# A change to a kernel

A Trainium2 kernel in raw Bass. Each change is traced through the code before it is run; then its result is given, and at the end why.

## The inputs

From the reference program:

~~~python
kernel_name = 'mk_decoder_preln_d1_seqx_r8_e9bd60'
~~~

The reference program's inputs, by name, type and shape:

~~~text
x: float32 [16, 56, 512]
ctx_4096: float32 [16, 1500, 512]
L0_attn_wq: float32 [512, 512]
L0_attn_wk: float32 [512, 128]
L0_attn_wv: float32 [512, 128]
L0_attn_wo: float32 [512, 512]
L0_xattn_Wq_d: float32 [512, 64]
L0_xattn_W_qk: float32 [64, 512]
L0_xattn_Wkv_d: float32 [512, 32]
L0_xattn_Wv_u: float32 [32, 512]
L0_ffn_gate: float32 [8, 16]
L0_ffn_kernel: float32 [512, 512]
L0_ffn_bias: float32 [512]
L0_ffn_lora_A: float32 [16, 32, 512]
L0_ffn_lora_B: float32 [16, 512, 32]
L0_ffn_lora_A_shared: float32 [32, 512]
L0_ffn_lora_B_shared: float32 [512, 32]
~~~

## The kernel

This version passes the check below. Parts that the changes do not touch are left out, as marked.

~~~python
from contextlib import ExitStack
import concourse.bass as bass
from concourse import mybir
F32 = mybir.dt.float32
F32R = mybir.dt.float32r
ALU = mybir.AluOpType
ACT = mybir.ActivationFunctionType
AX = mybir.AxisListType
B, S, D = 16, 56, 512
PAIRS = B // 2
SLOT = 64
CH = D // 128
G, R, HD = 8, 4, 16
H, L = 16, 32
LQ = D // 8
NK = 1500
KT = NK // 4
KC = 125
KG = KT // KC
HN = H * S
HALF = HN // 2
ROWT = HN // 128
KP = NK // 3
PIECES = ROWT * 3
RANK, NL = 32, 16
EPS = 1e-5
NEG = -1e30
PR = 8
STB = 2
MXB = 3
GROUPS = 2 * KG
# ... lines 32 to 69 stand in the diff
        for name in LAST_STEPS.get(g, []):
# ... lines 71 to 85 stand in the diff
DVE_HALVES = [(B - 2, 1), (B - 1, 0)]
PE_HALF = (B - 1, 1)
def pool_adds(b, half):
    return ADDS * (b * 2 + half - sum(h < (b, half) for h in DVE_HALVES + [PE_HALF]))
def dve_adds(b, half):
# ... lines 91 to 97 stand in the diff
    with ExitStack() as stack:
        def sb(name, shape, dt=F32):
            return stack.enter_context(nc.sbuf_tensor(name, shape, dt))
        def bank(name):
            return stack.enter_context(nc.psum_tensor(name, [128, 512], F32))
        def sem(name):
            return stack.enter_context(nc.semaphore(name))
        ctx_sb = sb("ctx_sb", [128, 2, CH, NK])
        wq_sb = sb("wq_sb", [128, CH, D])
        wk_sb = sb("wk_sb", [128, CH, 128])
        wv_sb = sb("wv_sb", [128, CH, 128])
        wo_sb = sb("wo_sb", [128, R, D])
        wqd_sb = sb("wqd_sb", [128, CH, LQ])
        wkv_sb = sb("wkv_sb", [128, CH, L])
        wqk_sb = sb("wqk_sb", [128, H * L])
        wvu_sb = sb("wvu_sb", [128, D])
        kern_sb = sb("kern_sb", [128, CH, D])
        a_sb = sb("a_sb", [128, CH, 2 * RANK])
        b_sb = sb("b_sb", [96, D])
        c_st = sb("c_st", [98, 4, NK], F32R)
        c_nat = sb("c_nat", [KC, 4, KG, 128])
# ... lines 119 to 121 left out
        acc = sb("acc", [KC, 2, H, 128])
        ox = sb("ox", [128, H, 2, S])
        p1 = sb("p1", [128, R * G, SLOT])
# ... lines 125 to 128 left out
        x3 = sb("x3", [128, D])
        x3n = sb("x3n", [128, D])
        xnt = sb("xnt", [128, CH, 128])
        qt = sb("qt", [128, R, 128])
        khat = sb("khat", [128, 2, G // 2, S])
# ... lines 134 to 140 stand in the diff
        m_t = sb("m_t", [2 * ROWT, 128])
        den = sb("den", [128, 512])
        r_den = sb("r_den", [128, H])
        y_t = sb("y_t", [128, H // 4, 128])
        ax_t = sb("ax_t", [96, 128])
# ... lines 146 to 150 left out
        ones = sb("ones", [128, L])
# ... lines 152 to 157 left out
        g8 = sb("g8", [128, PAIRS])
# ... lines 159 to 164 left out
        mx_ps = [bank(f"mx_ps{n}") for n in range(MXB)]
        pv_ps = bank("pv_ps")
        mi_ps = [bank(f"mi_ps{n}") for n in range(2)]
# ... lines 168 to 181 left out
        cst_in = [sem(f"cst_in{n}") for n in range(4)]
# ... lines 183 to 190 left out
        ln = [sem("ln0"), sem("ln1"), sem("ln2")]
# ... lines 192 to 212 left out
        v_sb = sem("v_sb")
        q1_sb = sem("q1_sb")
        s1_sb = sem("s1_sb")
# ... lines 216 to 224 left out
        a_f = sem("a_f")
        a_hi = sem("a_hi")
        a_lo = sem("a_lo")
        ct_sb = sem("ct_sb")
        mt_sb = sem("mt_sb")
# ... lines 230 to 234 left out
        f2_sb = sem("f2_sb")
        def step_bank(name, n):
            if n == PAIRS - 1 and name in ("DN", "DT"):
                return mx_ps[int(name == "DT")]
            if n == 0 and name in ("Ah", "A"):
# ... lines 240 to 245 stand in the diff
            dma(q_st[dst:dst + L, 0, :, t * 4 * S:(t + 1) * 4 * S].bitcast(F32),
                q_hl[t * L:(t + 1) * L, part, :, :].bitcast(F32)).then_inc(q_in[0][t], 16)
        def spread_m(dma, b):
            for part in range(2):
                dma(q_st[96 + part:97 + part, b // 2 % 2, b % 2, :].bitcast(F32)
                    .rearrange("a (j p) -> a j p", p=128),
                    m_t[part * ROWT:(part + 1) * ROWT, :]).then_inc(m_in[b % 2], 16)
        def st_bank(unit):
            if unit >= (B - 1) * 24:
                return [*st_ps, *mx_ps[1:]][unit % 4]
            return st_ps[unit % STB]
        def lora_bank(q):
            return [*st_ps, *mx_ps, pv_ps][q % 6]
        block = stack.enter_context(nc.Block())
        def run_bodies(body):
            for i in range(PAIRS + 1):
                body(i)
        @block.sync
        def _(sp):
            dma = sp.dma_start
            def load_x(n):
                if n >= 2:
                    sp.wait_ge(ln[1], 4 * (n - 2) + 1)
                dma(x_sb[:, n % 2, :], x[n].rearrange("b s d -> (b s) d")).then_inc(x_in[n % 2], 16)
            def load_ctx(b):
                if b >= 2:
                    sp.wait_ge(ps["A"], b - 1)
                dma(ctx_sb[:, b % 2, :, :],
                    ctx_t[b].rearrange("(p c) k -> p c k", c=CH)).then_inc(ctx_in[b % 2], 16)
            def load_ab(n):
                dma(a_sb[:, :, 0:RANK],
                    a_eff[n].rearrange("(c p) r -> p c r", p=128)).then_inc(ab_in, 16)
                dma(b_sb[0:RANK, :], b_eff[n]).then_inc(ab_in, 16)
            def spread_ct(b):
                for part, dst in ((0, 0), (1, L), (0, 2 * L)):
                    if dst == 0:
                        sp.wait_ge(a_hi, b + 1)
                    if dst == L:
# ... lines 284 to 290 stand in the diff
                for t in blocks:
                    for part, dst in ((0, 0), (0, L), (1, 2 * L)):
                        dma(q_st[dst:dst + L, n % 2, :, t * 4 * S:(t + 1) * 4 * S].bitcast(F32),
                            q_hl[t * L:(t + 1) * L, part, :, :].bitcast(F32)).then_inc(q_in[n % 2][t], 16)
            def store_y(n):
                sp.wait_ge(f2_sb, n + 1)
                for h in range(2):
                    dma(out[n, h], x3n[h * SLOT:h * SLOT + S, :]).then_inc(y_out, 16)
            load_x(0)
            dma(wk_sb[:, :, :], wk.rearrange("(c p) n -> p c n", p=128)).then_inc(w_k, 16)
            for c in range(2):
                dma(wq_sb[:, 2 * c:2 * c + 2, :], wq[c * 256:(c + 1) * 256, :].rearrange("(c p) n -> p c n", p=128))\
                    .then_inc(w_q, 16)
            dma(wv_sb[:, :, :], wv.rearrange("(c p) n -> p c n", p=128)).then_inc(w_v, 16)
            dma(wkv_sb[:, :, :], wkv_d.rearrange("(p c) n -> p c n", c=CH)).then_inc(w_latent, 16)
            load_ctx(0)
            dma(g8[:, :], gate_t).then_inc(raw_in, 16)
            a_rows, b_rows = (w.rearrange("n (e f) r -> (n e) (f r)", e=8) for w in (lora_a, lora_b))
            dma(lora_raw[0], a_rows).then_inc(raw_in, 16)
            dma(lora_raw[1], b_rows[:, 0:1536]).then_inc(raw_in, 16)
            dma(lora_raw[2], b_rows[:, 1536:2048]).then_inc(raw_in, 16)
            dma(wo_sb[:, :, :], wo.rearrange("(r p) n -> p r n", p=128)).then_inc(w_out, 16)
            load_ctx(1)
            load_x(1)
            dma(wqd_sb[:, :, :], wq_d.rearrange("(c p) n -> p c n", p=128)).then_inc(w_cross, 16)
            for half in range(2):
                dma(wqk_sb[half * LQ:(half + 1) * LQ, :], w_qk).then_inc(w_cross, 16)
            for t in range(4):
                dma(wvu_sb[t * L:(t + 1) * L, :], wv_u).then_inc(w_cross, 16)
            spread_ct(0)
            sp.wait_ge(qh_hi, 1)
            for t in range(2):
                spread_first_q(dma, 0, 0, t)
            sp.wait_ge(qh_lo, 1)
            spread_first_q(dma, 1, 2 * L, 0)
            for t in range(2, 4):
                spread_first_q(dma, 0, 0, t)
            spread_first_q(dma, 1, 2 * L, 2)
            sp.wait_ge(lora_ps, 4)
            dma(kern_sb[:, :, :], kern.rearrange("(c p) n -> p c n", p=128)).then_inc(w_ffn, 16)
            sp.wait_ge(pool_c, PADS_MADE)
            dma(a_sb[:, :, RANK:2 * RANK], lora_as.rearrange("(c p) r -> p c r", p=128)).then_inc(w_ffn, 16)
            dma(b_sb[RANK:2 * RANK, :], lora_bs).then_inc(w_ffn, 16)
# ... lines 334 to 341 stand in the diff
                        if name == "A":
                            spread_ct(n)
# ... lines 344 to 350 stand in the diff
                                spread_q((n + 1) // 2, (2, 3))
                        elif name == "Y":
                            load_ab(n)
                        elif name == "H":
                            spread_q(n, (0, 1))
                        elif name == "F2":
                            store_y(n)
                if i == 0:
                    sp.wait_ge(eff_out, 32)
            run_bodies(body)
            sp.wait_ge(y_out, 32 * PAIRS + 16)
        @block.tensor
        def _(pe):
            mm = pe.matmul
            def four_transposes(bank_, src):
                for c in range(4):
                    last = pe.transpose(bank_[:, c * 128:(c + 1) * 128], src[:, c * 128:(c + 1) * 128], ident[:, :])
                return last
# ... lines 369 to 372 left out
            def queries(o, heads, n):
                for r in heads:
                    for c in range(CH):
                        last = mm(rows_of(o[:, r * 128:(r + 1) * 128], n), wq_sb[:, c, r * 128:(r + 1) * 128],
                                  rows_of(xnt[:, c, :], n), start=(c == 0), stop=(c == CH - 1))
                return last
            def latents(o, slot, chunks):
                for c in chunks:
                    for t in range(4):
                        last = mm(o[t * L:(t + 1) * L, 0:KT], wkv_sb[:, c, :],
                                  ctx_sb[:, slot, c, t * KT:(t + 1) * KT], start=(c == 0), stop=(c == CH - 1))
                return last
            def fill(count, bank_=mx_ps[MXB - 1]):
                for _ in range(count):
                    mm(bank_[:, 0:128], ident[:, :], ident[:, :], start=True, stop=True)
            def step(name, n, i=0, g=0):
                if name == "M":
                    for p in n:
                        maxima(2 * i + g // GROUPS, p)
                if n == PAIRS - 1 and name in LAST_FILL:
                    fill(LAST_FILL[name])
                if name == "WA":
                    pe.wait_ge(q1_sb, n + 1)
                    pe.wait_ge(k_sb, 2 * n + 2)
                if name == "WB":
                    pe.wait_ge(s1_sb, 4 * n + 2)
                if name not in BANK:
                    return
                o = step_bank(name, n)
                slot = n % 2
                if name == "T1":
                    pe.wait_ge(ln[0], 3 * n + 3)
# ... lines 405 to 420 stand in the diff
                    last = queries(o, (2, 3), n)
                elif name in ("SA", "SB"):
                    for j in range(2):
                        r = 2 * (name == "SB") + j
                        for half in range(2):
                            rows = slice(half * 64, (half + 1) * 64)
                            for b in range(2):
                                last = mm(mi_ps[half][b * SLOT:(b + 1) * SLOT, j * 4 * S:(j + 1) * 4 * S],
                                          qt[rows, r, b * SLOT:(b + 1) * SLOT],
                                          khat[rows, b, :, :].rearrange("p g k -> p (g k)"), start=True, stop=True)
# ... lines 431 to 441 stand in the diff
                elif name == "O1":
                    pe.wait_ge(pt_sb, 4 * n + 4)
                    for b in range(2):
                        for g in range(G // 2):
                            last = mm(o[g * 32:(g + 1) * 32, b * 256:(b + 1) * 256], vhat[:, b, g, :],
                                      p1t[:, g, :, b * SLOT:(b + 1) * SLOT], start=True, stop=True)
                elif name == "Wh":
                    pe.wait_ge(o1_sb, n + 1)
                    for r in range(R // 2):
                        mm(o[:, :], qt[:, r, :], wo_sb[:, r, :], start=(r == 0), stop=False)
                    return
                elif name == "W1":
                    for r in range(R // 2, R):
                        last = mm(o[:, :], qt[:, r, :], wo_sb[:, r, :], start=False, stop=(r == R - 1))
                elif name == "T2":
                    pe.wait_ge(ln[1], 4 * n + 4)
                    last = four_transposes(o, xn)
                elif name == "CQ":
                    pe.wait_ge(t2_sb, n + 1)
                    for c in range(CH // 2):
                        for half in range(2):
                            k = half * (CH // 2) + c
                            last = mm(rows_of(o[half * LQ:(half + 1) * LQ, 0:128], n), wqd_sb[:, k, :],
# ... lines 465 to 470 stand in the diff
                        for t in range(4):
                            head = 4 * t + j
                            last = mm(o[t * L:(t + 1) * L, j * 2 * S:(j + 1) * 2 * S],
                                      wqk_sb[:, head * L:(head + 1) * L],
                                      cqt[:, :].rearrange("p (b s) -> p b s", b=2)[:, :, 0:S], start=True, stop=True)
# ... lines 476 to 481 stand in the diff
                elif name == "A":
                    last = latents(o, slot, (2, 3))
                elif name == "CT":
# ... lines 485 to 501 stand in the diff
                        pe.wait_ge(f2_sb, n)
                    pe.wait_ge(ox_sb, 4 * n + 4)
                    for h in range(H):
                        t, q = h % 4, h // 4
                        last = mm(o[t * 32:(t + 1) * 32, q * 2 * S:(q + 1) * 2 * S], wvu_sb[:, h * L:(h + 1) * L],
                                  ox[:, h, :, :].rearrange("p b s -> p (b s)"), start=True, stop=True)
                elif name == "DN" and n == PAIRS - 1:
                    pe.wait_ge(acc_done, pool_adds(B, 0))
                    pe.wait_ge(acc_dve, dve_adds(B, 0))
                    for b, heads in ((0, H), (1, H // 2)):
                        for t in range(4):
                            cells = o[t * L:(t + 1) * L, :].rearrange("p (q b s) -> p q b s", q=4, b=2)
                            last = mm(cells[:, 0:heads // 4, b, 0:S], ones[0:KC, :],
                                      acc[:, slot, t:heads:4, b * SLOT:b * SLOT + S], start=True, stop=True)
                elif name == "DN":
                    pe.wait_ge(yu_sb, n + 1)
                    pe.wait_ge(acc_done, pool_adds(2 * n + 2, 0))
                    for t in range(4):
                        last = mm(o[t * L:(t + 1) * L, :], ones[0:KC, :], acc[:, slot, t:H:4, :], start=True, stop=True)
                elif name == "DT":
                    pe.wait_ge(dn_sb, n + 1)
                    last = four_transposes(o, den)
                elif name == "YT":
                    pe.wait_ge(r_sb, n + 1)
                    pe.wait_ge(yu_sb, n + 1)
# ... lines 527 to 533 stand in the diff
                    pe.wait_ge(t3_sb, n + 1)
                    pe.wait_ge(ab_in, 32 * (n + 1))
                    for c in range(CH):
                        last = mm(rows_of(o[0:2 * RANK, 0:128], n), a_sb[:, c, :], rows_of(xnt[:, c, :], n),
                                  start=(c == 0), stop=(c == CH - 1))
                elif name == "Fh":
                    if 2 * n + 3 < B:
                        pe.wait_ge(mt_sb, 2 * n + 4)
                    for c in range(CH // 2):
                        mm(o[:, :], xnt[:, c, :], kern_sb[:, c, :], start=(c == 0), stop=False)
                    return
                elif name == "F2":
                    for c in range(CH // 2, CH):
                        mm(o[:, :], xnt[:, c, :], kern_sb[:, c, :], start=False, stop=False)
                    pe.wait_ge(f1_sb, n + 1)
                    last = mm(o[:, :], ax_t[:, :], b_sb[:, :], start=False, stop=True)
                last.then_inc(ps[name], 1)
            def scores(b, g, t):
# ... lines 552 to 555 left out
                if b == B - 1 and g == 0 and t == 2:
                    pe.wait_ge(red_done, B * PIECES)
# ... lines 558 to 564 left out
            def sums(b, g):
                half, k = g // KG, g % KG
                pe.wait_ge(exp_done, b * 24 + g * 4 + 4)
                if g == 0:
                    pe.wait_ge(ct_sb, b + 1)
                if k == 0 and b * 2 + half:
                    pe.wait_ge(ox_sb, b * 2 + half)
                for t in range(4):
                    unit = b * 24 + g * 4 + t
                    last = mm(pv_ps[t * L:(t + 1) * L, 0:HALF], c_nat[:, b % 4, k, t * L:(t + 1) * L],
                              p_ring[:, unit % PR, :], start=(k == 0), stop=(k == KG - 1))
                last.then_inc(pv_done, 1)
            def last_counts(b, g):
                half, k = g // KG, g % KG
                pe.wait_ge(exp_done, b * 24 + g * 4 + 4)
                if k == 0:
                    pe.wait_ge(red_done, B * PIECES)
                for u in range(4):
                    ring = p_ring[:, (b * 24 + g * 4 + u) % PR, :].rearrange("p (q t s) -> p t q s", q=2, t=4)
                    for t in range(4):
                        cells = mx_ps[0][t * L:(t + 1) * L, :].rearrange("p (q b s) -> p q b s", q=4, b=2)
                        mm(cells[:, half * 2:half * 2 + 2, 1, 0:S], ones[0:KC, :], ring[:, t, :, :],
                           start=(k == 0 and u == 0), stop=(k == KG - 1 and u == 3))
            def maxima(b, p):
                j, k = p // 3, p % 3
                if p == 0:
                    pe.wait_ge(cst_in[b % 4], 16 * 12 * (b // 4 + 1))
                if b % 2 == 0 and k == 0:
                    for t in Q_BLOCKS.get(j, ()):
                        pe.wait_ge(q_in[b // 2 % 2][t], 16 * 3 * (b // 4 + 1))
                if b * PIECES + p >= MXB:
                    pe.wait_ge(red_done, b * PIECES + p - MXB + 1)
                mm(mx_ps[(b * PIECES + p) % MXB][:, 0:KP], q_st[0:96, b // 2 % 2, b % 2, j * 128:(j + 1) * 128],
                   c_st[0:96, b % 4, k * KP:(k + 1) * KP], start=True, stop=True).then_inc(mx_done, 1)
            def lora_factors(since, until):
                pe.wait_ge(gk_done, 1)
                for q in range(since, until):
                    if q >= 6:
                        pe.wait_ge(lora_sb, q - 5)
                    part, k = (q // 4, q % 4) if q < 7 else (2, 0)
                    mm(lora_bank(q)[0:64, :], gkron[:, :, :].rearrange("p i e -> p (i e)"),
                       lora_raw[part][:, k * 512:(k + 1) * 512], start=True, stop=True)\
                        .then_inc(lora_ps, 1)
            pe.wait_ge(pool_c, IDENT_MADE)
            fill(10, mx_ps[0])
            step("T1", 0)
            fill(2, mx_ps[0])
            pe.wait_ge(w_k, 16)
            step("K", 0)
# ... lines 614 to 622 left out
            pe.wait_ge(s1_sb, 4)
# ... lines 624 to 634 left out
            pe.wait_ge(a_lo, 1)
# ... lines 636 to 646 left out
            def body(i):
                for g in range(2 * GROUPS):
                    part, gg = g // GROUPS, g % GROUPS
# ... lines 650 to 652 left out
                    for t in range(4):
# ... lines 654 to 659 left out
                        if t == 1 and 0 <= bl < B:
                            sums(bl, gl)
                    for name, n in steps_of(i, g):
                        if name in ("Ah", "A") and n == 1:
# ... lines 664 to 670 left out
        def _(act):
            def copy(dst, src, scale=1.0):
                return act.activation(dst, src, ACT.Copy, scale=scale)
            def normalise(which, n, src, dst):
                act.wait_ge(ln_shift[which], n + 1)
# ... lines 676 to 688 stand in the diff
                elif name == "N2":
                    normalise(2, n, x3[:, :], x3n[:, :])
                if name == "XC":
                    act.wait_ge(ln[1], 4 * n + 4)
                    if n + 2 >= PAIRS:
                        act.wait_ge(f2_sb, n)
                    copy(x3[:, :], x2_sb[:, n % 2, :]).then_inc(x3_base, 1)
                    return
                if name not in ("T1", "VC", "Q1", "P0", "P1", "P2", "P3", "SE0", "SE1", "O1", "T2", "CQ", "H", "A",
                                "CT", "MT", "Y", "DN", "T3", "F1"):
                    return
                if name in ("SE0", "SE1"):
# ... lines 701 to 703 left out
                    act.activation(rows, rows, ACT.Exp).then_inc(soft_e, 1)
                    return
                name = "V" if name == "VC" else name
                o = step_bank(name, n)
                act.wait_ge(ps[name], n + 1)
# ... lines 709 to 717 stand in the diff
                    copy(qt[:, :, :].rearrange("p r s -> p (r s)"), o[:, :], scale=float(HD) ** -0.5)\
                        .then_inc(q1_sb, 1)
                elif name[0] == "P":
                    copy(p1t[:, :, int(name[1]), :], o[:, :].rearrange("p (g s) -> p g s", g=4)).then_inc(pt_sb, 1)
                elif name == "O1":
                    copy(qt[:, :, :].rearrange("p r (b s) -> p b r s", b=2),
                         o[:, :].rearrange("p (b r s) -> p b r s", b=2, r=R)).then_inc(o1_sb, 1)
                elif name == "T2":
                    copy(xnt[:, :, :].rearrange("p c s -> p (c s)"), o[:, :]).then_inc(t2_sb, 1)
                elif name == "CQ":
                    copy(cqt[:, :], o[:, 0:128]).then_inc(cq_sb, 1)
                elif name == "H":
                    if n >= 2:
                        act.wait_ge(st_done, 24 * (2 * n - 2))
                    if n:
                        for s in q_in[(n - 1) % 2]:
                            act.wait_ge(s, 16 * 3 * ((n - 1) // 2 + 1))
                    copy(q_hl[:, 0, :, :].rearrange("p b (j s) -> p b j s", s=S),
# ... lines 736 to 750 stand in the diff
                elif name == "Y":
                    copy(y_t[:, :, :].rearrange("p q (b s) -> p q b s", b=2)[:, :, :, 0:S],
                         o[:, 0:448].rearrange("p (q b s) -> p q b s", q=4, b=2)).then_inc(yu_sb, 1)
                elif name == "DN":
                    copy(den[:, :].rearrange("p (q b s) -> p q b s", q=4, b=2)[:, :, :, 0:S],
                         o[:, :].rearrange("p (q b s) -> p q b s", q=4, b=2)[:, :, :, 0:S]).then_inc(dn_sb, 1)
                elif name == "T3":
                    copy(xnt[:, :, :].rearrange("p c s -> p (c s)"), o[:, :]).then_inc(t3_sb, 1)
                elif name == "F1":
                    copy(ax_t[0:2 * RANK, :], o[0:2 * RANK, 0:128]).then_inc(f1_sb, 1)
            def exponential(b, g, t):
# ... lines 762 to 773 left out
                act.activation(p_ring[:, unit % PR, :], st_bank(unit)[0:KC, 0:HALF], ACT.Exp,
                               scale=float(L) ** -0.5).then_inc(exp_done, 1)
            def out_of_sums(b, half):
                act.wait_ge(pv_done, b * 6 + half * KG + KG)
                if b % 2 == 0 and half == 0 and b:
                    act.wait_ge(ps["Y"], b // 2)
# ... lines 780 to 813 left out
            def body(i):
                for g in range(2 * GROUPS):
                    part, gg = g // GROUPS, g % GROUPS
# ... lines 817 to 832 left out
        def _(ve):
            def statistics(which, n, src):
                s = ln[which]
                k = (3 * n, 4 * n + 1, 5 * n + 2)[which]
                ve.bn_stats(stats[:, which, 0:6], src).then_inc(s, 1)
# ... lines 838 to 842 left out
            def normalise(which, n, src, dst):
                ve.wait_ge(ln_pow[which], n + 1)
                ve.tensor_scalar(dst, src, mv[:, which, 0:1], rstd[:, which, 1:2], ALU.subtract, ALU.mult)\
                    .then_inc(ln[which], 1)
            def step(name, n, i=0, g=0):
                if name == "M":
                    for p in n:
                        reduce_piece(2 * i + g // GROUPS, p)
                    return
                slot = n % 2
                if name == "L0":
                    ve.wait_ge(x_in[slot], 16 * (n // 2 + 1))
                    if n:
                        ve.wait_ge(ln[0], 3 * n)
                    statistics(0, n, x_sb[:, slot, :])
                elif name == "N0" and n == 0:
                    normalise(0, n, x_sb[:, slot, :], xn[:, :])
                elif name == "N1" and n == 0:
# ... lines 861 to 867 stand in the diff
                    negated_maxima(n)
                elif name in ("SM0", "SM1"):
                    softmax(n, int(name[2]))
                elif name in ("SN0", "SN1"):
                    softmax_end(n, int(name[2]))
                if name not in BANK:
                    return
                o = step_bank(name, n)
                if name in ("K", "SA", "SB", "W1", "H", "DT", "YT", "F2"):
                    ve.wait_ge(ps[name], n + 1)
                if name == "K":
                    for b in range(2):
                        k = o[:, b * SLOT:b * SLOT + S].unsqueeze(1).to_broadcast([128, G // 2, S])
                        ve.tensor_tensor(khat[:, b, :, :], k, gmask[:, :].unsqueeze(2).to_broadcast([128, G // 2, S]),
                                         ALU.mult).then_inc(k_sb, 1)
                elif name in ("SA", "SB"):
                    j = 2 * (name == "SB")
                    rows = p1[:, :, :].rearrange("p (r a g) k -> p r a g k", r=R, a=2)
                    mask = cmask[:, :].unsqueeze(1).unsqueeze(1).to_broadcast([128, 2, G // 2, S])
                    for half in range(2):
                        ve.tensor_tensor(rows[:, j:j + 2, half, :, 0:S],
                                         mi_ps[half][:, 0:G * S].rearrange("p (r g k) -> p r g k", r=2, g=G // 2),
                                         mask, ALU.add).then_inc(s1_sb, 1)
                elif name == "W1":
                    if n:
                        ve.wait_ge(ln[1], 4 * n)
                    if n >= 2:
                        ve.wait_ge(x3_base, n - 1)
                    ve.tensor_tensor(x2_sb[:, slot, :], o[:, :], x_sb[:, slot, :], ALU.add).then_inc(ln[1], 1)
                    ve.wait_ge(ln[1], 4 * n + 1)
# ... lines 898 to 904 left out
                elif name == "DT":
                    ve.reciprocal(r_den[:, :], o[:, 0:H * L:L]).then_inc(r_sb, 1)
                elif name == "YT":
                    if n:
                        ve.wait_ge(ln[2], 5 * n)
                    ve.wait_ge(y_out, 32 * n + 16)
                    ve.wait_ge(r_sb, n + 1)
                    ve.tensor_tensor(x3n[:, :].rearrange("p (h d) -> p h d", d=L),
                                     o[:, :].rearrange("p (h d) -> p h d", d=L),
                                     r_den[:, :].unsqueeze(2).to_broadcast([128, H, L]), ALU.mult).then_inc(ln[2], 1)
                    ve.wait_ge(ln[2], 5 * n + 1)
                    ve.wait_ge(x3_base, n + 1)
                    ve.tensor_tensor(x3[:, :], x3n[:, :], x3[:, :], ALU.add).then_inc(ln[2], 1)
                    ve.wait_ge(ln[2], 5 * n + 2)
                    statistics(2, n, x3[:, :])
                elif name == "F2":
                    ve.tensor_tensor(x3n[:, :], o[:, :], x3[:, :], ALU.add).then_inc(f2_sb, 1)
            def softmax(n, k):
                rows = p1[:, k * 2 * G:(k + 1) * 2 * G, 0:S]
                most = sm[:, 0, k * 2 * G:(k + 1) * 2 * G]
                ve.wait_ge(s1_sb, 4 * n + 2 * k + 2)
# ... lines 926 to 939 left out
            def add_up(b, g):
                half = g // KG
                dst = acc[:, b // 2 % 2, half * 8:(half + 1) * 8, b % 2 * SLOT:b % 2 * SLOT + S]
                for t in range(4):
                    unit = b * 24 + g * 4 + t
                    k = unit % 12
                    if k == 0:
                        continue
                    ve.wait_ge(exp_done, unit + 1)
                    if k == 1:
                        first = p_ring[:, (unit - 1) % PR, :].rearrange("p (h s) -> p h s", s=S)
                    else:
                        ve.wait_ge(acc_dve, dve_adds(b, half) + k - 1)
                        first = dst
                    ve.tensor_tensor(dst, first, p_ring[:, unit % PR, :].rearrange("p (h s) -> p h s", s=S),
                                     ALU.add).then_inc(acc_dve, 1)
            def reduce_piece(b, p):
                unit = b * PIECES + p
                ve.wait_ge(mx_done, unit + 1)
                ve.tensor_reduce(mx_p[:, p:p + 1], mx_ps[unit % MXB][:, 0:KP], AX.X, ALU.max).then_inc(red_done, 1)
            def negated_maxima(b):
# ... lines 961 to 964 left out
                if b:
                    ve.wait_ge(ps["MT"], b)
# ... lines 967 to 986 left out
            def body(i):
                for g in range(2 * GROUPS):
                    part, gg = g // GROUPS, g % GROUPS
# ... lines 990 to 1000 left out
        def _(po):
            def add_up(b, half, since=1, until=ADDS):
                if (b, half) in DVE_HALVES:
                    return
                if 0 <= b < B:
                    base = pool_adds(b, half)
                    dst = acc[:, b // 2 % 2, half * 8:(half + 1) * 8, b % 2 * SLOT:b % 2 * SLOT + S]
                for k in range(since, until + 1):
                    if 0 <= b < B:
                        unit = (b * 2 + half) * 12 + k
                        po.wait_ge(exp_done, unit + 1)
                        if k == 1:
                            first = p_ring[:, (unit - 1) % PR, :].rearrange("p (h s) -> p h s", s=S)
                        else:
                            po.wait_ge(acc_done, base + k - 1)
                            first = dst
                        po.tensor_tensor(dst, first, p_ring[:, unit % PR, :].rearrange("p (h s) -> p h s", s=S),
                                         ALU.add).then_inc(acc_done, 1)
            def power(which, n):
                if not 0 <= n < PAIRS:
                    return
                po.wait_ge(ln[which], (3 * n + 2, 4 * n + 3, 5 * n + 4)[which])
                po.tensor_tensor(rstd[:, which, 0:1], mv[:, which, 1:2], eps_col[:, :], ALU.add)\
                    .then_inc(ln_eps[which], 1)
                po.wait_ge(ln_eps[which], n + 1)
                po.tensor_tensor(rstd[:, which, 1:2], rstd[:, which, 0:1], minus_half[:, :], ALU.pow)\
                    .then_inc(ln_pow[which], 1)
                po.wait_ge(ln_pow[which], n + 1)
                po.wait_ge(ln_neg[which], n + 1)
                po.tensor_tensor(rstd[:, which, 2:3], mv[:, which, 2:3], rstd[:, which, 1:2], ALU.mult)\
                    .then_inc(ln_shift[which], 1)
# ... lines 1032 to 1045 left out
            make(po.memset(p1[:, :, S:SLOT], 0.0))
            assert made[0] == MASKS_MADE
            po.wait_ge(dve_c, 1)
            power(0, 0)
# ... lines 1050 to 1055 left out
            make(po.memset(c_st[96:98, :, :].bitcast(F32), 1.0))
            assert made[0] == CST_MADE
            po.wait_ge(raw_in, 16 * 4)
            po.wait_ge(dve_c, 3)
            po.tensor_tensor(gkron[:, :, :], g8[:, :].unsqueeze(2).to_broadcast([128, PAIRS, 8]),
# ... lines 1061 to 1068 stand in the diff
                if i < PAIRS:
                    for half in range(2):
                        add_up(2 * i - 1, half)
                add_up(2 * i, 0)
# ... lines 1073 to 1079 stand in the diff
    import concourse.bacc as bacc
    from concourse.bass_utils import run_bass_kernel_spmd
    a = {k: np.asarray(v) for k, v in inputs.items()}
    arrays = {
        "x": np.pad(a["x"].reshape(PAIRS, 2, S, D), ((0, 0), (0, 0), (0, SLOT - S), (0, 0))),
# ... lines 1085 to 1111 left out
~~~

## The check

Each version is built for the chip and then run in the instruction-level simulator with its race detector on. The run must end, and the outputs must be finite and agree with the reference within bounds. A version can fail by a data race, a semaphore race, a deadlock, NaN or inf, wrong values, a read of memory that it has not written, or a refusal by the build. The simulator fills memory that was never written with NaN and refuses most reads of bytes that still belong to an earlier tile.

## Change 1, to the kernel above

~~~diff
--- before.py
+++ after.py
@@ -32,38 +32,49 @@
 ADDS = 4 * KG - 1
 IDENT_MADE, MASKS_MADE, PADS_MADE, CST_MADE, ALL_MADE = 2, 6, 11, 12, 13
 Q_BLOCKS = {0: (0,), 1: (1,), 3: (2,), 5: (3,)}
-PIECES_IN = [3, 2, 4, 0, 0, 0, 0, 3, 4, 0, 3, 0]
+PIECES_IN = [3, 3, 1, 2, 0, 0, 0, 3, 4, 0, 3, 0]
 FIRST_PIECES_IN = [3, 2, 4, 0, 0, 0, 2, 4, 4, 0, 0, 0]
 STEPS = [
-    [("Ah", "a"), ("M", 2), ("L0", "n"), ("M", 1), ("A", "a")],
-    [("AS", "a"), ("CT", "a"), ("M", 1), ("T1", "n")],
-    [("K", "n"), ("M", 1), ("Qh", "n"), ("M", 3), ("Q1", "n")],
-    [("WA", "n"), ("M", 1), ("SA", "n"), ("M", 2), ("WB", "n"), ("M", 1), ("NM", "m"), ("SB", "n"), ("SM0", "n"),
-     ("SM1", "n")],
-    [("Ah", "b"), ("MT", "m"), ("SE0", "n"), ("A", "b"), ("AS", "b"), ("SE1", "n"), ("V", "n"),
-     ("SN0", "n")],
-    [("CT", "b"), ("SN1", "n")],
+    [("T1", "n"), ("M", 2), ("K", "n"), ("M", 1)],
+    [("Qh", "n"), ("M", 3), ("Q1", "n"), ("M", 2)],
+    [("M", 1), ("WA", "n"), ("SA", "n")],
+    [("SM0", "n"), ("WB", "n"), ("SB", "n"), ("M", 3), ("Ah", "a"), ("SE0", "n"), ("A", "a"), ("NM", "m"),
+     ("SM1", "n"), ("AS", "a")],
+    [("MT", "m"), ("V", "n"), ("CT", "a"), ("SE1", "n"), ("SN0", "n")],
+    [("Ah", "b"), ("A", "b"), ("SN1", "n"), ("AS", "b")],
     [("P0", "n"), ("M", 1), ("P1", "n"), ("M", 1), ("P2", "n"), ("P3", "n"), ("XC", "f"), ("M", 1)],
     [("O1", "n"), ("M", 3), ("Y", "f")],
     [("DN", "f"), ("Wh", "n"), ("M", 1), ("W1", "n"), ("M", 1), ("DT", "f")],
-    [("YT", "f"), ("M", 1), ("T2", "n"), ("M", 1), ("CQ", "n"), ("M", 1), ("H", "n")],
-    [("NM", "o"), ("T3", "f")],
+    [("YT", "f"), ("M", 1), ("T2", "n"), ("M", 1), ("CT", "b"), ("CQ", "n"), ("M", 1), ("H", "n")],
+    [("NM", "o"), ("L0", "x"), ("T3", "f")],
     [("MT", "o"), ("F1", "f"), ("Fh", "f"), ("F2", "f")],
 ]
-BANK = {"Ah": (1, 0), "A": (1, 0), "CT": (1, 0), "MT": (0, 1), "T1": 1, "K": 1, "Qh": 0, "Q1": 0,
-        "SA": (0, 1), "SB": (0, 1), "V": 0, "P0": 1, "P1": 0, "P2": 1, "P3": 0, "O1": 0, "Y": 1,
+BANK = {"Ah": (1, 0), "A": (1, 0), "CT": (1, 0), "MT": (0, 1), "T1": 0, "K": 1, "Qh": 0, "Q1": 0,
+        "SA": (0, 1), "SB": (0, 1), "V": 1, "P0": 1, "P1": 0, "P2": 1, "P3": 0, "O1": 0, "Y": 1,
         "DN": 1, "Wh": 0, "W1": 0, "DT": 1, "YT": 1, "T2": 0, "CQ": 0, "H": 1, "T3": 0,
         "F1": 0, "Fh": 1, "F2": 1}
-FIRST_STEPS = {9: STEPS[9] + [("NM", "o")], 10: [("MT", "o")], 11: []}
+FIRST_STEPS = {0: [("Ah", "a"), ("M", 2), ("L0", "n"), ("M", 1), ("A", "a")],
+               1: [("AS", "a"), ("CT", "a"), ("M", 1), ("T1", "n")],
+               2: [("K", "n"), ("M", 1), ("Qh", "n"), ("M", 3), ("Q1", "n")],
+               3: [("WA", "n"), ("M", 1), ("SA", "n"), ("M", 2), ("WB", "n"), ("M", 1), ("NM", "m"), ("SB", "n"),
+                   ("SM0", "n"), ("SM1", "n")],
+               4: [("Ah", "b"), ("MT", "m"), ("SE0", "n"), ("A", "b"), ("AS", "b"), ("SE1", "n"), ("V", "n"),
+                   ("SN0", "n")],
+               5: [("SN1", "n")],
+               9: STEPS[9] + [("NM", "o")], 10: [("MT", "o"), ("L0", "x")], 11: []}
 def pieces_in(i):
     return PIECES_IN if i else FIRST_PIECES_IN
 def steps_in(i, g):
     return STEPS[g] if i else FIRST_STEPS.get(g, STEPS[g])
-BETWEEN = {(1, 1): [("AH", "a"), ("N0", "n")], (5, 1): [("VC", "n")], (9, 2): [("N1", "n")], (10, 1): [("N2", "f")]}
+BETWEEN = {(0, 1): [("N0", "n")], (5, 1): [("VC", "n")], (9, 2): [("N1", "n")], (10, 1): [("N2", "f")]}
+FIRST_BETWEEN = {(0, 1): [], (1, 1): [("N0", "n")]}
 def between(i, g, t):
-    for name, w in BETWEEN.get((g, t), []):
-        n = {"n": i + 1, "f": i - 1, "a": 2 * i + 1}[w]
-        if 0 <= n < (PAIRS if w in "nf" else B):
+    hooks = BETWEEN.get((g, t), [])
+    if i == 0:
+        hooks = FIRST_BETWEEN.get((g, t), hooks)
+    for name, w in hooks:
+        n = {"n": i + 1, "f": i - 1}[w]
+        if 0 <= n < PAIRS:
             yield name, n
 def steps_of(i, g):
     if i == PAIRS:
@@ -71,15 +82,15 @@
             yield name, PAIRS - 1
         return
     done = sum(pieces_in(i)[g // GROUPS * GROUPS:g + 1])
-    done += sum(w for h in range(g // GROUPS * GROUPS, g) for name, w in STEPS[h] if name == "M")
+    done += sum(w for h in range(g // GROUPS * GROUPS, g) for name, w in steps_in(i, h) if name == "M")
     for name, w in steps_in(i, g):
         if name == "M":
             if 2 * i + g // GROUPS < B:
                 yield name, range(done, done + w)
             done += w
             continue
-        n = {"n": i + 1, "f": i - 1, "a": 2 * i + 1, "b": 2 * i + 2, "m": 2 * i, "o": 2 * i + 1}[w]
-        if 0 <= n < (PAIRS if w in "nf" else B):
+        n = {"n": i + 1, "x": i + 2, "f": i - 1, "a": 2 * i + 1, "b": 2 * i + 2, "m": 2 * i, "o": 2 * i + 1}[w]
+        if 0 <= n < (PAIRS if w in "nxf" else B):
             yield name, n
 LAST_STEPS = {6: ["XC"], 7: ["DN", "Y"], 8: ["DT"], 9: ["YT"], 10: ["T3"], 11: ["F1", "Fh", "F2"]}
 LAST_FILL = {"Y": 2, "YT": 2, "T3": 14, "F1": 2}
@@ -91,7 +102,7 @@
     return ADDS * sum(h < (b, half) for h in DVE_HALVES)
 def pieces_within(i, g):
     done = sum(pieces_in(i)[g // GROUPS * GROUPS:g])
-    done += sum(w for h in range(g // GROUPS * GROUPS, g) for name, w in STEPS[h] if name == "M")
+    done += sum(w for h in range(g // GROUPS * GROUPS, g) for name, w in steps_in(i, h) if name == "M")
     return range(done, done + pieces_in(i)[g])
 def decoder_layer(nc, x, ctx_t, wq, wk, wv, wo, wq_d, w_qk, wkv_d, wv_u, gate_t, kern, bias,
                   lora_a, lora_b, lora_as, lora_bs, out):
@@ -134,7 +145,7 @@
         vhat = sb("vhat", [128, 2, G // 2, 2 * HD])
         cqt = sb("cqt", [128, 128])
         ct_f = sb("ct_f", [128, KT])
-        ct_hl = sb("ct_hl", [128, 2, KT], F32R)
+        ct_hl = sb("ct_hl", [128, 2, 2, KT], F32R)
         mx_p = sb("mx_p", [128, PIECES])
         nm = sb("nm", [128, ROWT])
         nm_hl = sb("nm_hl", [128, 2, ROWT], F32R)
@@ -240,6 +251,8 @@
                 return mx_ps[MXB - 1]
             if n == 0 and name == "V":
                 return mx_ps[MXB - 2]
+            if n == 1 and name == "T1":
+                return mi_ps[1]
             b = BANK[name]
             return mi_ps[b[n % 2] if isinstance(b, tuple) else b]
         def spread_first_q(dma, part, dst, t):
@@ -284,7 +297,10 @@
                         sp.wait_ge(a_lo, b + 1)
                     for t in range(4):
                         dma(c_st[dst:dst + L, b % 4, t * KT:(t + 1) * KT].bitcast(F32),
-                            ct_hl[t * L:(t + 1) * L, part, :].bitcast(F32)).then_inc(cst_in[b % 4], 16)
+                            ct_hl[t * L:(t + 1) * L, b % 2, part, :].bitcast(F32)).then_inc(cst_in[b % 4], 16)
+                    if dst == 0 and b % 2 and b > 1:
+                        sp.wait_ge(mt_sb, b)
+                        spread_m(dma, b - 1)
             def spread_q(n, blocks):
                 sp.wait_ge(qh_hi, n + 1)
                 sp.wait_ge(qh_lo, n + 1)
@@ -334,8 +350,8 @@
             dma(b_sb[2 * RANK:2 * RANK + 1, :], bias).then_inc(y_out, 16)
             def body(i):
                 if 2 * i + 2 < B:
-                    if i:
-                        load_x(i + 1)
+                    if i + 2 < PAIRS:
+                        load_x(i + 2)
                     load_ctx(2 * i + 2)
                 for g in range(2 * GROUPS):
                     for name, n in steps_of(i, g):
@@ -344,7 +360,7 @@
                             if n % 2 and n + 2 < B:
                                 load_ctx(n + 2)
                         elif name == "MT":
-                            if n != 1:
+                            if n == 0 or (n % 2 and n > 1):
                                 sp.wait_ge(mt_sb, n + 1)
                                 spread_m(dma, n)
                             if n % 2 and n + 1 < B:
@@ -405,16 +421,17 @@
                     last = four_transposes(o, xn)
                 elif name == "K":
                     pe.wait_ge(t1_sb, n + 1)
+                    if n >= 3:
+                        pe.wait_ge(f2_sb, n - 2)
                     for c in range(CH):
                         last = mm(rows_of(o[:, 0:128], n), wk_sb[:, c, :], rows_of(xnt[:, c, :], n), start=(c == 0), stop=(c == CH - 1))
                 elif name == "V":
-                    if n:
-                        pe.wait_ge(mt_sb, 2 * n - 1)
+                    cells = o[:, KG * 128:(KG + 1) * 128] if n else o[:, 0:128]
                     for c in range(CH):
-                        last = mm(o[:, 0:128], xnt[:, c, :], wv_sb[:, c, :], start=(c == 0), stop=(c == CH - 1))
+                        last = mm(cells, xnt[:, c, :], wv_sb[:, c, :], start=(c == 0), stop=(c == CH - 1))
                 elif name == "Qh":
-                    if n:
-                        pe.wait_ge(ct_sb, 2 * n)
+                    if n == 1:
+                        pe.wait_ge(ct_sb, 2)
                     queries(o, (0, 1), n)
                     return
                 elif name == "Q1":
@@ -431,11 +448,17 @@
                 elif name in ("P0", "P1", "P2", "P3"):
                     r = int(name[1])
                     if r == 0:
-                        pe.wait_ge(ct_sb, 2 * n + 1)
+                        if n:
+                            pe.wait_ge(a_f, 2 * n + 1)
+                            pe.wait_ge(a_lo, 2 * n + 1)
+                            pe.wait_ge(v_sb, 4 * n + 4)
+                        else:
+                            pe.wait_ge(ct_sb, 1)
                     if r % 2 == 0:
                         pe.wait_ge(soft_n, 6 * n + 3 * (r // 2) + 3)
-                    if r == 1:
-                        pe.wait_ge(v_sb, 4 * n + 4)
+                    if r == 1 and n:
+                        pe.wait_ge(ct_sb, 2 * n)
+                        pe.wait_ge(mt_sb, 2 * n - 1)
                     if r >= 2:
                         pe.wait_ge(pt_sb, 4 * n + r - 1)
                     last = four_transposes(o, p1[:, r * G:(r + 1) * G, :].rearrange("p g k -> p (g k)"))
@@ -465,6 +488,8 @@
                                       rows_of(xnt[:, k, :], n), start=(c == 0), stop=(c == CH // 2 - 1))
                 elif name == "H":
                     pe.wait_ge(cq_sb, n + 1)
+                    if n:
+                        pe.wait_ge(ct_sb, 2 * n + 1)
                     if n >= 2:
                         pe.wait_ge(ln[2], 5 * n - 9)
                     for j in range(4):
@@ -476,6 +501,8 @@
                 elif name == "Ah":
                     if n % 2 == 0 and n:
                         pe.wait_ge(s1_sb, 2 * n + 4)
+                    if n % 2 and 1 < n < B - 1:
+                        pe.wait_ge(s1_sb, 2 * n + 6)
                     pe.wait_ge(ctx_in[slot], 16 * (n // 2 + 1))
                     latents(o, slot, (0, 1))
                     return
@@ -485,17 +512,15 @@
                     pe.wait_ge(a_f, n + 1)
                     if n:
                         pe.wait_ge(a_lo, n + 1)
+                    if n % 2 == 0 and n >= 4:
+                        pe.wait_ge(ln[2], 5 * (n // 2) - 9)
                     for k in range(KG):
                         last = pe.transpose(o[0:KC, k * 128:(k + 1) * 128], ct_f[:, k * KC:(k + 1) * KC], ident[:, :])
                 elif name == "MT":
-                    if n % 2 == 0 and n + 2 < B:
-                        pe.wait_ge(s1_sb, 2 * n + 7)
-                    if n == B - 2:
-                        pe.wait_ge(ct_sb, B)
                     if n % 2 and n + 1 < B:
                         pe.wait_ge(qh_lo, n // 2 + 2)
                     pe.wait_ge(nm_step, 3 * n + 3)
-                    last = pe.transpose(o[0:2 * ROWT, 0:128],
+                    last = pe.transpose(o[0:2 * ROWT, KG * 128:(KG + 1) * 128],
                                         nm_hl[:, :, :].rearrange("p a j -> p (a j)").bitcast(F32), ident[:, :])
                 elif name == "Y":
                     if n + 2 >= PAIRS:
@@ -527,7 +552,7 @@
                     last = four_transposes(o, y_t[:, :, :].rearrange("p q s -> p (q s)"))
                 elif name == "T3":
                     if n + 2 == PAIRS:
-                        pe.wait_ge(mt_sb, B - 1)
+                        pe.wait_ge(ct_sb, B)
                     pe.wait_ge(ln[2], 5 * n + 5)
                     last = four_transposes(o, x3n)
                 elif name == "F1":
@@ -676,13 +701,11 @@
                 act.activation(dst, src, ACT.Identity, bias=rstd[:, which, 2:3], scale=rstd[:, which, 1:2])\
                     .then_inc(ln[which], 1)
             def high_part(b, o):
-                if b:
-                    act.wait_ge(cst_in[(b - 1) % 4], 16 * 12 * ((b - 1) // 4 + 1))
-                copy(ct_hl[:, 0, :], o[:, 0:KT]).then_inc(a_hi, 1)
+                if b >= 2:
+                    act.wait_ge(cst_in[(b - 2) % 4], 16 * 12 * ((b - 2) // 4 + 1))
+                copy(ct_hl[:, b % 2, 0, :], o[:, 0:KT]).then_inc(a_hi, 1)
             def step(name, n, i=0, g=0):
-                if name == "AH":
-                    high_part(n, step_bank("A", n))
-                elif name == "N0":
+                if name == "N0":
                     normalise(0, n, x_sb[:, n % 2, :], xn[:, :])
                 elif name == "N1":
                     normalise(1, n, x2_sb[:, n % 2, :], xn[:, :])
@@ -709,9 +732,10 @@
                 if name == "T1":
                     copy(xnt[:, :, :].rearrange("p c s -> p (c s)"), o[:, :]).then_inc(t1_sb, 1)
                 elif name == "V":
+                    first = KG * 128 if n else 0
                     for b in range(2):
                         for h in range(2):
-                            src = o[b * SLOT:(b + 1) * SLOT, 0:128].rearrange("p (g e d) -> p g e d", g=4, e=2)
+                            src = o[b * SLOT:(b + 1) * SLOT, first:first + 128].rearrange("p (g e d) -> p g e d", g=4, e=2)
                             copy(vhat[h * 64:(h + 1) * 64, b, :, h * HD:(h + 1) * HD], src[:, :, h, :])\
                                 .then_inc(v_sb, 1)
                 elif name == "Q1":
@@ -736,15 +760,14 @@
                          o[:, 0:448].rearrange("p (j b s) -> p b j s", j=4, b=2)).then_inc(qh_hi, 1)
                 elif name == "A":
                     copy(ct_f[:, :], o[:, 0:KT]).then_inc(a_f, 1)
-                    if n % 2 == 0:
-                        high_part(n, o)
+                    high_part(n, o)
                 elif name == "CT":
                     copy(c_nat[:, n % 4, :, :].rearrange("p k l -> p (k l)"), o[0:KC, 0:KG * 128])\
                         .then_inc(ct_sb, 1)
                 elif name == "MT":
                     if n:
                         act.wait_ge(m_in[(n - 1) % 2], 32 * ((n - 1) // 2 + 1))
-                    copy(m_t[:, :], o[0:2 * ROWT, 0:128]).then_inc(mt_sb, 1)
+                    copy(m_t[:, :], o[0:2 * ROWT, KG * 128:(KG + 1) * 128]).then_inc(mt_sb, 1)
                     if n == 1:
                         act.wait_ge(mt_sb, n + 1)
                         spread_m(act.dma_start, n)
@@ -861,7 +884,8 @@
                     normalise(1, n, x2_sb[:, slot, :], xn[:, :])
                 elif name == "AS":
                     ve.wait_ge(a_hi, n + 1)
-                    ve.tensor_tensor(ct_hl[:, 1, :], step_bank("A", n)[:, 0:KT], ct_hl[:, 0, :].bitcast(F32),
+                    ve.tensor_tensor(ct_hl[:, n % 2, 1, :], step_bank("A", n)[:, 0:KT],
+                                     ct_hl[:, n % 2, 0, :].bitcast(F32),
                                      ALU.subtract)\
                         .then_inc(a_lo, 1)
                 elif name == "NM":
@@ -1061,8 +1085,8 @@
                              e8[:, :].unsqueeze(1).to_broadcast([128, PAIRS, 8]), ALU.mult).then_inc(gk_done, 1)
             power(1, 0)
             def body(i):
-                power(0, i + 1)
                 if i == 0:
+                    power(0, 1)
                     po.wait_ge(eff_out, 32)
                     make(po.memset(acc[:, :, :, :], 1.0))
                     assert made[0] == ALL_MADE
@@ -1073,7 +1097,9 @@
                 power(1, i + 1)
                 add_up(2 * i, 1, until=3)
                 power(2, i - 1)
-                add_up(2 * i, 1, since=4)
+                add_up(2 * i, 1, since=4, until=8)
+                power(0, i + 2)
+                add_up(2 * i, 1, since=9)
             run_bodies(body)
 def kernel(**inputs):
     import numpy as np
~~~

### Trace

1. Hunks, in order.
   - `PIECES_IN`, `STEPS`, `FIRST_STEPS` and `BETWEEN` are rescheduled. In `BANK`, T1 moves to 0 and V to 1. A new letter `x` means i+2.
   - The piece counts use `steps_in`.
   - `ct_hl` gains a dimension of 2.
   - `step_bank` sends T1 n=1 to `mi_ps[1]`.
   - SP: `spread_ct` also spreads m of b-1, and `load_x(i + 2)` is used.
   - PE: waits change in K, V, Qh, P0, P1, H, Ah, CT, MT and T3. V (n>0) and MT use columns 384:512.
   - ACT: `high_part` runs for every n, and the V and MT sources move.
   - DVE: AS uses slot n%2.
   - Pool: `power(0, i + 2)` comes late in the body.

2. Pieces. KT=375, KG=3, GROUPS=6, ROWT=7, PIECES=21.
   - Steady part 0: 3+3+1+2=9, plus M of 3+5+1+3=12, gives 21.
   - Part 1: 3+4+3=10, plus 3+3+2+3=11, gives 21.
   - First part 0: 9 plus 3+1+4+4=12 gives 21.
   - NM `m` at g=3 follows all 21. The counts agree.

3. Layer-norm 0 pipeline. Does `L0` for i+2 overwrite live statistics?
   - It does `ve.wait_ge(ln[0], 3 * n)`. For n=2 that is 6, which includes N0 of n=1.
   - `load_x(i+2)` waits for `ln[1]` at 4i+1, which is W1 of pair i, the last reader of that x slot.
   - N0 at hook (0,1) of body i writes `xn`. T2 of pair i was already awaited by ACT in its own earlier step. Closed.

4. Pool order. Could `power(0, i+2)` starve the adds and deadlock?
   - DN in body i needs the adds of batch 2i-1, so batch 2i belongs to g=6..11.
   - Adds of half 1 with k=9..11 are units of g=11. L0 `x` is at g=10.
   - Unit 21 of a batch has its ring slot reused by unit 29, which is in the next body. No cycle forms.
   - i=0 has `power(0, 1)` at the head and `power(0, 2)` late. At i=6 and i=7 the argument is 8 and 9, both rejected by `0 <= n < PAIRS`.

5. `ct_hl`.
   - Slot b%2 is rewritten after `cst_in[(b - 2) % 4]` reaches 192*((b-2)//4+1). For b=2 that is 192, i.e. 12 DMAs of 16, all of batch 0.
   - Batch 6 waits for `cst_in[0]` at 384, the second use. Correct.
   - Growth is 3000 bytes per partition. The total cannot be formed because several allocations are left out.

6. `spread_m`. n=0 goes from MT, n=1 from ACT, odd n>1 from MT.
   - Even n>0 goes from `spread_ct(n+1)` after `mt_sb` reaches n+1. For n=14 that is b=15 in body 7.
   - Every n is covered once, and the MT that is waited for needs no later SP work.

7. Bytes in the two `mi_ps` banks, steady body.
   - T1 (bank 0) follows F1, whose copy F2 awaited through `f1_sb`.
   - K n=3 waits for `f2_sb` at 1, covering F2 of pair 0. `t1_sb` also puts K behind the earlier MT copy on ACT.
   - SA follows both `k_sb` and `q1_sb`.
   - Ah odd waits for `s1_sb` at 2n+6. For n=3 that is 12, so SA and SB of pair 2 are all read.
   - P0 waits for `a_f`, `a_lo` and `v_sb`. P1 waits for `ct_sb` and `mt_sb`.
   - CT even, n=4, waits for `ln[2]` at 1, so YT of pair 0 is read. H waits for that CT's copy.
   - By columns nothing overlaps.

8. Body i=7.
   - T3 n=6 waits for `ct_sb` at 16. The MT 14 copy precedes the CT 15 copy on ACT, a strict FIFO.
   - Y waits for `f2_sb`. By columns this is closed too.

9. Do columns suffice? V in body 0 follows `("Ah", "b"), ("MT", "m"), ("SE0", "n"), ("A", "b"), ("AS", "b"), ("SE1", "n"), ("V", "n")`.
   - A with n=2 has bank `(1, 0)[0]` = 1, columns 0:375. V with n=1 now has bank 1, columns 384:512.
   - The old V sat in bank 0 with a `mt_sb` wait. The new branch is `cells = o[:, KG * 128:(KG + 1) * 128] if n else o[:, 0:128]` followed at once by matmuls, with no wait.
   - On PE, V comes directly after A. As A completes, ACT starts `copy(ct_f[:, :], o[:, 0:KT])` and then `high_part`, and DVE runs AS, all reading bank 1.
   - Nothing orders V's writes after `a_f`, `a_hi` or `a_lo`. The only later wait on these, in P0, comes after V.

10. Is that a conflict? The Trainium skill's PSUM page says TensorE writing a bank and quadrant while ScalarE or VectorE reads it collides, disjoint columns included. It asks for ordering by bank and quadrant, not address. V writes all four quadrants, and A is read over all 128 partitions.

11. The steady body repeats it.
   - A n=2i+1 is in bank 0, and MT n=2i is also in bank 0 at columns 384:512.
   - MT waits for `nm_step` at 3n+3. DVE runs NM before SM1 and AS, so AS can still be reading bank 0 when MT writes it.
   - CT odd in bank 0 waits for `a_f` and `a_lo` but not for `mt_sb`, so it may write while ACT copies MT.
   - Ah even in bank 1 may write while VC still reads V.

12. Does sharing break accumulation? The groups do not interleave: A has ended before V's `start=True`. Only bits are cleared, and no later matmul adds to A. Values are right if the accesses happen not to meet.

13. Weighing. Schedule, counts, slots and semaphore values close, and so does every overlap by bytes. What remains is same-bank access by PE against ACT and DVE with no ordering, met first at V n=1 beside A n=2 in body 0. A detector that judges PSUM by bank would report it, while one that judges by bytes would let it through. The forecast is a PSUM bank conflict, with real doubt because the columns are kept apart so consistently.

Verdict before the run: it fails with a data race (chance of passing: 46 in 100).

### Result

The version failed with a data race.

~~~text
PsumBankConflict: PSUM bank conflict (core 0): Activation READ(mi_ps1) and the earlier PE WRITE(mi_ps1) both use PSUM bank 7, partitions 0-31, and nothing orders them: the earlier instruction is PE instruction #242 and engine Activation is only synchronized with PE instructions through #238.
Prior Instruction I-863 :  PE Matmult out=[dt.float32@mi_ps1_set+384:[[512, 128], [1, 128]]] in=[dt.float32@wv_sb_set+384:[[512, 128], [1, 128]], dt.float32@xnt_set+384:[[512, 128], [1, 128]]] start_tensor_calc=False stop_tensor_calc=True tile_size=(128, 128) tile_position=(0, 0)  update:S[ps_V]++1
Current Instruction I-4545 : ACT Activation wait:S[ps_A]>=3 out=[dt.float32@ct_f_set:[[375, 128], [1, 375]]] in=[dt.float32@mi_ps1_set:[[512, 128], [1, 375]], 0, 1, 0] func=ActivationFunctionType.Copy  update:S[a_f]++1
~~~

## Trying a fix

Step 9 found this: PE instruction #242 is the last matmul of V n=1, and Activation's `ct_f` read of A n=2, released by `ps_A` at 3, knows PE only through #238. Step 11 names the sibling gaps at MT, odd CT and even Ah. PE needs waits on the readers.

~~~diff
--- before.py
+++ after.py
@@ -427,4 +427,6 @@
                         last = mm(rows_of(o[:, 0:128], n), wk_sb[:, c, :], rows_of(xnt[:, c, :], n), start=(c == 0), stop=(c == CH - 1))
                 elif name == "V":
+                    if n == 1:
+                        pe.wait_ge(a_lo, 3)
                     cells = o[:, KG * 128:(KG + 1) * 128] if n else o[:, 0:128]
                     for c in range(CH):
@@ -504,4 +506,6 @@
                     if n % 2 and 1 < n < B - 1:
                         pe.wait_ge(s1_sb, 2 * n + 6)
+                    if n > 2 and n % 2 == 0:
+                        pe.wait_ge(v_sb, 2 * n + 4)
                     pe.wait_ge(ctx_in[slot], 16 * (n // 2 + 1))
                     latents(o, slot, (0, 1))
@@ -515,4 +519,6 @@
                     if n % 2 == 0 and n >= 4:
                         pe.wait_ge(ln[2], 5 * (n // 2) - 9)
+                    if n % 2 and n > 1:
+                        pe.wait_ge(mt_sb, n)
                     for k in range(KG):
                         last = pe.transpose(o[0:KC, k * 128:(k + 1) * 128], ct_f[:, k * KC:(k + 1) * KC], ident[:, :])
@@ -521,4 +527,6 @@
                         pe.wait_ge(qh_lo, n // 2 + 2)
                     pe.wait_ge(nm_step, 3 * n + 3)
+                    if n % 2 == 0:
+                        pe.wait_ge(a_lo, n + 2)
                     last = pe.transpose(o[0:2 * ROWT, KG * 128:(KG + 1) * 128],
                                         nm_hl[:, :, :].rearrange("p a j -> p (a j)").bitcast(F32), ident[:, :])
~~~

`a_lo` follows `a_hi`, so it covers both engines' reads of A before V n=1 and even MT. `mt_sb` guards odd CT and `v_sb` guards even Ah. The exceptions matter: in body 0, CT 1 precedes MT 0 and Ah 2 precedes V 1, so waits there would deadlock. Each counted increment comes from work PE has already issued. A deadlock through left-out engine loops, or an unseen race in a later body, remains possible. Chance of passing: 84 in 100.

The patched version passed the check.

The run confirms that PE waits on the readers clear the reported conflict and that these waits do not deadlock in the simulator; the patched version was not run on a chip. The patch cures the fault and keeps the new banks and schedule. It gives up the overlap of V n=1 and even MT with AS, of odd CT with MT's copy, and of even Ah with VC. No run tested the last three waits alone. The printed code shows no further place to mend.

## Why change 1 failed

The rule that decides the case, in the message and on the Trainium skill's PSUM page, is that engines are kept apart by bank and 32-partition quadrant, whatever the columns. Before the change V n=1 was in bank 0, behind a `mt_sb` wait, while A n=2 was in bank 1, so no ordering between them was needed.

A chip would likely be harmed (not run): V follows A at once while ACT reads, and the skill says such a collision ends in error 1004, with reads mostly wrong.

The trace in hindsight. The forecast was right. Step 9 decided it, and step 10 supplied the rule. The result settles the doubt of step 13: the detector judges PSUM by bank, so separate columns do not help. One sentence of step 9 is too strong: P0 does not hold the only later wait, since CT n=2, at g=9 of the first body, also waits for `a_f` and `a_lo`. That wait too comes after V, so the conclusion stands. Step 4's placing of units in g=11 rests on left-out loop lines.

Step 11's further conflicts were not reported, since the run stopped at the first body's pair. The patched version guards each of them with a wait on the reader's count, so its pass does not show whether the detector would have reported them.

To carry over. When a change packs a second tensor into unused columns of a PSUM bank, check that each PE write there is ordered, by a wait or a chain of waits, against every ACT or DVE access to the bank's other columns in the same quadrants, since the rule goes by bank and quadrant.
